# A change to a kernel

A Trainium2 kernel in raw Bass. Each change is traced through the code before it is run; then its result is given, and at the end why.

## The inputs

From the reference program:

~~~python
kernel_name = 'mk_decoder_postln_d1_seqx_r8_cc8c5e'
~~~

The reference program's inputs, by name, type and shape:

~~~text
x: float32 [32, 64, 256]
ctx_2048: float32 [32, 64, 256]
L0_attn_w_project: float32 [768, 256]
L0_attn_w_out: float32 [256, 256]
L0_xattn_Wq: float32 [64, 64]
L0_xattn_bq: float32 [64]
L0_xattn_Wk: float32 [64, 64]
L0_xattn_bk: float32 [64]
L0_xattn_Wv: float32 [64, 64]
L0_xattn_bv: float32 [64]
L0_xattn_Wo: float32 [64, 64]
L0_xattn_bo: float32 [64]
L0_ffn_w1: float32 [1024, 256]
L0_ffn_b1: float32 [1024]
L0_ffn_ln_g: float32 [1024]
L0_ffn_ln_b: float32 [1024]
L0_ffn_w2: float32 [256, 1024]
L0_ffn_b2: float32 [256]
~~~

## The kernel

This version passes the check below. Parts that the changes do not touch are left out, as marked.

~~~python
from contextlib import ExitStack
import numpy as np
import concourse.bass as bass
from concourse import mybir
ALU = mybir.AluOpType
ACT = mybir.ActivationFunctionType
AXL = mybir.AxisListType
F32 = mybir.dt.float32
BF16 = mybir.dt.bfloat16
P = 128
D = 256
NPAIR = 16
SEQ = 64
SH, SD = 16, 16
XH, XC = 8, 8
INNER = 1024
# ... lines 17 to 20 left out
HALF, HH = 64, XH // 2
ROW_M = 6 * XC
K_MAX, K_EXP = ROW_M, ROW_M + 2
XW = ("qA", "qB", "kA", "kB", "v", "o")
# ... lines 25 to 31 stand in the diff
        self.v = 2 * turn + off
        self.p = off % 2
        self.uses = turn + off // 2
        self.ring, self.rounds = off % 3, off // 3
        self.slot, self.laps = off % 4, off // 4
    def plus(self, n):
        return Pair(self.turn, self.off + n)
class Event:
    def __init__(self, sem, steps):
        self.sem, self.steps = sem, steps
    def at(self, pair, step):
        return self.steps * pair.v + step
def build_layer(nc, x, xT, ctx, wpT, woT, xW, xB, rows, w1T, w2T, attn_tables, rotary_tables, out):
    with ExitStack() as outer:
# ... lines 46 to 48 left out
        def bank(name, dt=F32):
            return es.enter_context(nc.psum_tensor(name, [P, 2048 // (2 if dt == BF16 else 4)], dt))
# ... lines 51 to 56 left out
        att_tab = sb("att_tab", [P, P + SEQ + 4])
# ... lines 58 to 70 left out
        row_tab = sb("row_tab", [P, SEQ + D + 3 * INNER])
# ... lines 72 to 75 left out
        wsum, wmean, winv = sb("wsum", [P, 2]), sb("wmean", [P, 2]), sb("winv", [P, 2])
# ... lines 77 to 81 left out
        US = sb("US", [P, 2, D])
        RD = sb("RD", [P, 16])
        AN = sb("AN", [P, 2, 2, SEQ])
# ... lines 85 to 87 left out
        g_b = [bank(f"g_b{n}") for n in range(2)]
        ln1 = event("ln1", 7)
        u_sb, ut_ps, u_nrm = event("u_sb", 2), event("ut_ps", 2), event("u_nrm", 4)
        at_ps, at_sb, xo_ps = event("at_ps"), event("at_sb"), event("xo_ps")
        ln2 = event("ln2", 7)
# ... lines 93 to 95 left out
        X = sb("X", [P, 2, D])
        XT = sb("XT", [P, 2, 2, P])
        C = sb("C", [P, 4, D])
        QK = sb("QK", [P, 4, P])
        KM = sb("KM", [P, 2, 4, P])
        VS = sb("VS", [P, D])
        VM = sb("VM", [P, 2, D])
        smax = sb("smax", [P, SH])
        SP = sb("SP", [P, SH, SEQ])
        ssum, srec = sb("ssum", [P, SH]), sb("srec", [P, SH])
        PT = sb("PT", [P, 8, P])
        AO = sb("AO", [P, 2, P])
        Y1, st1, mv1, rs1 = sb("Y1", [P, D]), sb("st1", [P, 6]), sb("mv1", [P, 2]), sb("rs1", [P, 3])
# ... lines 109 to 112 left out
        KA = sb("KA", [P, 6, HH, D], BF16)
        VA = sb("VA", [P, 2, 2, 2, XH, 32])
        MX = sb("MX", [P, 2, 2, HH, 2])
        MR = sb("MR", [64, P], BF16)
# ... lines 117 to 128 stand in the diff
        qk_ps, qk_sb, km = event("qk_ps"), event("qk_sb"), event("km", 2)
        vs_ps, vs_sb = event("vs_ps"), event("vs_sb", 3)
        crossed = sem("crossed")
        sc_ps, sc_sub = event("sc_ps"), event("sc_sub", 4)
        s_exp, s_sum, s_norm = event("s_exp", 2), event("s_sum", 2), event("s_norm")
        pt_ps, pt_sb = event("pt_ps", 2), event("pt_sb", 2)
        ao_ps, ao_sb, op_ps = event("ao_ps"), event("ao_sb"), event("op_ps")
# ... lines 136 to 146 left out
        s_wabs, s_wtot, s_wq = sem("s_wabs"), sem("s_wtot"), sem("s_wq")
# ... lines 148 to 151 left out
        def wait(eng, ev, pair, step):
            eng.wait_ge(ev.sem, ev.at(pair, step))
        def carry_wait():
            nc.vector.tensor_copy(unused[:], half[:])
        def real(pair):
            return 0 <= pair.v < NPAIR
        def has(pair, back):
            return not isinstance(pair.v, int) or pair.v >= back
        def tile_at(i, n):
            return i.plus(n // 16), n % 16
        def u_transpose(pe, i, b, ps):
            wait(pe, u_sb, i, b + 1)
            for u in range(2):
                for s4 in range(2):
                    q = 2 * u + s4
                    last = nc.tensor.transpose(ps[:, P * q:P * q + P], US[:, s4, P * u:P * u + P], ident)
            last.then_inc(ut_ps.sem, 1)
        def att_transpose(pe, i, ps):
            wait(pe, u_nrm, i, 4)
            for u in range(2):
                last = nc.tensor.transpose(ps[:, P * u:P * u + P], AN[:, u].rearrange("p b c -> p (b c)"), ident)
            last.then_inc(at_ps.sem, 1)
        def x_out_proj(pe, i, ps):
            wait(pe, at_sb, i, 1)
            nc.tensor.matmul(ps[:, 0:D], xw["o"], AT[:, :], start=True, stop=True).then_inc(xo_ps.sem, 1)
        def at_copy(act, i, g):
            wait(act, at_ps, i, 1)
            if has(i, 1):
                wait(act, xo_ps, i.plus(-1), 1)
            nc.scalar.activation(AT[:, :], g_b[g][:, 0:D], ACT.Identity, bias=xb["v"]).then_inc(at_sb.sem, 1)
        def square_sum(act, i):
            wait(act, ln2, i, 7)
            if has(i, 1):
                act.wait_ge(s_sq, i.v)
            nc.scalar.activation(sqs[:].unsqueeze(1), XALL[:, bass.ds(i.v, 1), :], ACT.Square,
                                 accum_out=sumsq[:, bass.ds(i.v, 1)]).then_inc(s_sq, 1)
        def u_norm(dve, i, b, g):
# ... lines 189 to 201 left out
        def norm2_stats(dve, i, g):
# ... lines 203 to 219 left out
        def rstd(pool, ev, i, mv, rs):
            wait(pool, ev, i, 3)
            nc.gpsimd.tensor_tensor(rs[:, 0:1], mv[:, 1:2], epsc[:], ALU.add).then_inc(ev.sem, 1)
            wait(pool, ev, i, 4)
            nc.gpsimd.tensor_tensor(rs[:, 1:2], rs[:, 0:1], half[:], ALU.pow).then_inc(ev.sem, 1)
            wait(pool, ev, i, 5)
            nc.gpsimd.tensor_scalar(rs[:, 2:3], mv[:, 0:1], rs[:, 1:2], -1.0, ALU.mult, ALU.mult).then_inc(ev.sem, 1)
        def bodies(eng, body):
            for k in range(-LEAD, NPAIR):
                body(Pair(0, k))
        @block.sync
        def _(sp):
            def load_x(a):
                if has(a, 2):
                    wait(sp, ln1, a.plus(-2), 1)
                sp.dma_start(X[:, a.p, :], x[bass.ds(a.v, 1)].rearrange("o p d -> (o p) d")).then_inc(ld_x[a.p], 16)
            def load_xT(a):
                if has(a, 2):
                    wait(sp, qk_ps, a.plus(-2), 1)
                    wait(sp, vs_ps, a.plus(-2), 1)
                sp.dma_start(XT[:, a.p], xT[bass.ds(a.v, 1)].rearrange("o p k t -> (o p) k t")).then_inc(ld_xT[a.p], 16)
            def load_c(j):
                if has(j, 4):
                    wait(sp, xv_ps, j.plus(-4), 1)
                    wait(sp, ro_ps["k"], j.plus(-4), 1)
                sp.dma_start(C[:, j.slot, :], ctx[bass.ds(j.v, 1)].rearrange("o p d -> (o p) d")).then_inc(ld_c[j.slot], 16)
            def store_parts(n, j):
                if has(j, 2):
                    sp.wait_ge(expand[n][j.plus(-2).ring], NEXPAND * (j.plus(-2).rounds + 1))
                wait(sp, split[n], j, 5)
                dst = parts_hbm[n][j.p].rearrange("t r x -> r t x")
                for slots, parts in (((0, 2), (0, 2)), ((2, 4), (1, 3))) if n == "q" else (((0, 3), (0, 3)), ((3, 4), (1, 2))):
                    sp.dma_start(dst[:, slice(*slots)], part[n][:, slice(*parts)]).then_inc(stored[n][j.p], 16)
# ... lines 253 to 258 stand in the diff
                    src = parts_hbm[n][j.p].rearrange("t (e c w) x -> e c t (w x)", e=2, c=XC)[e]
                    first = src[:, 0:1].broadcast_to([XC, 3, 2 * HH * D]) if n == "q" else src[:, 0:3]
                    for g, group in enumerate((first, src[:, 1:4])):
                        low = HALF * e + 3 * XC * g
                        sp.dma_start(dst[low:low + 3 * XC, 2 * j.ring:2 * j.ring + 2].rearrange("p b h x -> p (b h x)"),
                                     group).then_inc(expand[n][j.ring], 16)
            def cross_values(a):
                if has(a, 1):
                    wait(sp, ao_ps, a.plus(-1), 1)
                wait(sp, vs_sb, a, 1)
                for b in range(2):
                    src, dst = slice(SEQ * b, SEQ * b + SEQ), slice(SEQ - SEQ * b, 2 * SEQ - SEQ * b)
                    sp.dma_start(VM[dst, b].rearrange("p (j e f) -> p j e f", e=2, f=SD)[:, :, 1 - b],
                                 VS[src, :].rearrange("p (j e f) -> p j e f", e=2, f=SD)[:, :, 1 - b]).then_inc(crossed, 16)
            def max_rows(i, b):
                wait(sp, mt_sb, i, 2 * b + 2)
                for m in range(2):
                    sp.dma_start(QA[ROW_M + m:ROW_M + m + HALF + 1:HALF, 2 * i.ring + b].rearrange("e h (u t) -> e (h u) t", u=2),
                                 MR[32 * m:32 * m + 16, :]).then_inc(mrow[i.ring][b], 16)
            p0, p1, p2, p3 = (Pair(0, a) for a in range(4))
            sp.dma_start(wp[:], wpT.rearrange("(k p) n -> p k n", p=P)).then_inc(ld_wp, 16)
            load_xT(p0)
            sp.dma_start(att_tab[:], attn_tables).then_inc(ld_att, 16)
            load_c(p0)
            sp.dma_start(xw_all[:], xW).then_inc(ld_cross, 16)
            sp.dma_start(xb_all[:], xB).then_inc(ld_cross, 16)
            sp.dma_start(rot_tab[:], rotary_tables).then_inc(ld_cross, 16)
            load_xT(p1)
            load_x(p0)
            sp.dma_start(wout[:], woT.rearrange("(k p) n -> p k n", p=P)).then_inc(ld_cross, 16)
            load_c(p1)
# ... lines 290 to 322 stand in the diff
            last_read = {}
            def use(bank, ev, pair, step):
                if bank.name in last_read:
                    pe.wait_ge(*last_read[bank.name])
# ... lines 327 to 333 stand in the diff
                                                XT[:, a.p, k, :], start=k == 0, stop=k == 1)
# ... lines 335 to 347 stand in the diff
                    wait(pe, km, a, c + 1)
                    for r in range(2):
                        for b in range(2):
                            last = nc.tensor.matmul(g_b[r][SEQ * b:SEQ * b + SEQ, D * c:D * c + D],
                                                    QK[HALF * r:HALF * r + HALF, c, SEQ * b:SEQ * b + SEQ],
                                                    KM[HALF * r:HALF * r + HALF, c, :, SEQ * b:SEQ * b + SEQ],
                                                    start=False, stop=True, skip_group_check=True)
                last.then_inc(sc_ps.sem, 1)
# ... lines 356 to 369 stand in the diff
                for j in range(8):
                    for b in range(2):
                        col = P * (j // 4) + SEQ * b
                        last = nc.tensor.matmul(ps[32 * (j % 4):32 * (j % 4) + 32, col:col + SEQ],
                                                VM[:, b, 32 * j:32 * j + 32], PT[:, j, SEQ * b:SEQ * b + SEQ],
# ... lines 375 to 381 stand in the diff
                last.then_inc(op_ps.sem, 1)
            def rotary_proj(n, bank, j):
                pe.wait_ge(ld_cross, NCROSS)
                if n == "q":
                    wait(pe, ln1, j, 7)
# ... lines 387 to 390 left out
                ps = use(bank, ro_sb[n], j, 2)
                nc.tensor.matmul(ps[:, 0:D], xw[n + "A"], src, start=True, stop=True)
                nc.tensor.matmul(ps[:, D:2 * D], xw[n + "B"], src, start=True, stop=True).then_inc(ro_ps[n].sem, 1)
            def xv_proj(v):
                pe.wait_ge(ld_c[v.slot], 16 * (v.laps + 1))
                ps = use(g_b[1], xv_sb, v, 1)
                for s in range(2):
                    last = nc.tensor.matmul(ps[:, P * s:P * s + P], C[:, v.slot, P * s:P * s + P], xw["v"],
                                            start=True, stop=True)
                last.then_inc(xv_ps.sem, 1)
            def max_ready(i, n):
                if n == 0:
                    pe.wait_ge(expand["q"][i.ring], NEXPAND * (i.rounds + 1))
                    pe.wait_ge(expand["k"][i.ring], NEXPAND * (i.rounds + 1))
# ... lines 405 to 418 left out
            def max_transpose(i, b, g):
                ps = use(g_b[g], mt_sb, i, 2 * b + 2)
                wait(pe, mx_red, i, 8 * b + 8)
                nc.tensor.matmul(ps[0:16, 0:P], MX[:, b].rearrange("p e h u -> p (e h u)"), ident,
                                 start=True, stop=True).then_inc(mt_ps.sem, 1)
            def exp_ready(i, n):
                b = n // 8
                if n % 8 == 0:
                    pe.wait_ge(mrow[i.ring][b], NMROW * (i.rounds + 1))
                if has(i, 1) or n >= 2:
                    pe.wait_ge(e_sb.sem, 16 * i.v + n - 1)
            def exp_head(i, n, k):
                b, s4, sc, low = n // 8, (n // 4) % 2, (n // 2) % 2, HALF * (n % 2)
                h = 2 * s4 + k
                m = nc.tensor.matmul(e_b[n % 2][:, D * k:D * k + D],
                                     KA[low:low + K_EXP, 2 * i.ring + b, h, P * sc:P * sc + P],
                                     QA[low:low + K_EXP, 2 * i.ring + b, h, :], start=True, stop=True)
                if k == 1:
                    m.then_inc(e_ps.sem, 1)
            def pv_quad(i, m):
# ... lines 439 to 449 stand in the diff
            def weight_total(g):
                use(g_b[g], Event(s_wq, 0), Pair(0, 0), 1)
                pe.wait_ge(s_wabs, 2)
                pe.wait_ge(s_late, 4)
                nc.tensor.matmul(g_b[g][:, 0:2], ones[:], wsum[:], start=True, stop=True).then_inc(s_wtot, 1)
            pe.wait_ge(ld_wp, 16)
            pe.wait_ge(s_tab, 2)
            pe.wait_ge(s_init, NINIT)
            def body(i):
                prev, nxt, j, a = i.plus(-1), i.plus(1), i.plus(2), i.plus(3)
                for s in range(16):
# ... lines 461 to 468 left out
                        max_head(ahead, n, 1)
                    if real(i):
# ... lines 471 to 510 stand in the diff
        def _(act):
            def qk_copy(a):
                wait(act, qk_ps, a, 1)
# ... lines 514 to 533 stand in the diff
                for g in range(2):
                    wait(act, pt_ps, a, g + 1)
# ... lines 536 to 547 stand in the diff
                if b == 1 or has(i, 1):
                    act.wait_ge(mrow[before.ring][1 - b], NMROW * (before.rounds + 1))
                nc.scalar.activation(MR[0:16, :], g_b[g][0:16, 0:P], ACT.Copy, scale=-1.0).then_inc(mt_sb.sem, 1)
# ... lines 551 to 556 left out
            def u_copy(i, b):
                wait(act, pv, i, 4 * b + 4)
                if b == 1:
# ... lines 560 to 566 stand in the diff
            def xv_copy(v):
                wait(act, xv_ps, v, 1)
                if has(v, 2):
                    wait(act, pv, v.plus(-2), 8)
                act.wait_ge(s_ones, 1)
                nc.scalar.activation(VA[:, v.p].rearrange("p s b h c -> p (s b) h c")[:, :, :, 0:XC],
                                     g_b[1][:, 0:D].rearrange("p (q h c) -> p q h c", q=4, h=XH),
                                     ACT.Copy).then_inc(xv_sb.sem, 1)
            def weight_sum(k):
                act.wait_ge(ld_ffn, 48)
                nc.scalar.activation((w1q, w2q)[k][:].rearrange("p k n -> p (k n)"), (w1f, w2f)[k][:], ACT.Abs,
                                     accum_out=wsum[:, k:k + 1]).then_inc(s_wabs, 1)
            def weight_round(k):
                act.wait_ge(s_wq, 2)
                act.wait_ge(s_late, 4)
# ... lines 582 to 626 stand in the diff
            wait(pool, qk_sb, a, 1)
            for c in range(2):
                if has(a, 1):
                    wait(pool, sc_ps, a.plus(-1), 1)
                nc.gpsimd.tensor_tensor(KM[:, c], QK[:, 2 + c, :].unsqueeze(1).broadcast_to([P, 4, P]),
                                        kmask.unsqueeze(2).broadcast_to([P, 4, P]), ALU.mult).then_inc(km.sem, 1)
        def self_norm(eng, ops, a):
            wait(eng, s_sum, a, 2)
            ops.tensor_tensor(SP[:], SP[:], srec[:].unsqueeze(2).broadcast_to([P, SH, SEQ]),
                              ALU.mult).then_inc(s_norm.sem, 1)
        def split_parts(eng, ops, n, j):
# ... lines 638 to 640 left out
            ops.tensor_tensor(full[n][:], a, b, ALU.add).then_inc(ev.sem, 1)
            if has(j, 1):
                eng.wait_ge(stored[n][1 - j.p], NSTORE * (j.plus(-1).uses + 1))
            s0, s1, s2 = PART_SLOT[n]
            ops.tensor_tensor(part[n][:, s0, :], a, b, ALU.add).then_inc(ev.sem, 1)
# ... lines 646 to 649 left out
            wait(eng, ev, j, 4)
            ops.tensor_tensor(part[n][:, s2, :], full[n][:], part[n][:, s1, :], ALU.subtract).then_inc(ev.sem, 1)
# ... lines 652 to 665 stand in the diff
                                        smax[:].rearrange("p (c r k) -> p c r k", c=2, r=2)[:, :, r].unsqueeze(3)
                                        .broadcast_to([P, 2, 4, SEQ]), ALU.subtract).then_inc(sc_sub.sem, 1)
            def self_sum(a):
                wait(dve, s_exp, a, 2)
                if has(a, 1):
                    wait(dve, s_norm, a.plus(-1), 1)
                nc.vector.tensor_reduce(ssum[:], SP[:], AXL.X, ALU.add).then_inc(s_sum.sem, 1)
                wait(dve, s_sum, a, 1)
                nc.vector.reciprocal(srec[:], ssum[:]).then_inc(s_sum.sem, 1)
            def norm1_stats(a):
                wait(dve, op_ps, a, 1)
# ... lines 677 to 683 stand in the diff
                nc.vector.bn_aggr(mv1[:], st1[:]).then_inc(ln1.sem, 1)
            def rotate(n, bank, j):
# ... lines 686 to 688 left out
                for m, tab in ((0, cos), (1, sin)):
                    nc.vector.scalar_tensor_tensor(out=rot[n][:, m, :], in0=bank[:, D * m:D * m + D],
                                                   scalar=xb[n + "AB"[m]], in1=tab[:],
                                                   op0=ALU.add, op1=ALU.mult).then_inc(ro_sb[n].sem, 1)
            def max_tile(i, n):
# ... lines 694 to 697 left out
                nc.vector.tensor_reduce(MX[:, b, e, 2 * q:2 * q + 2, u],
                                        mx_b[n % 2][:, :].rearrange("p (e s) -> p e s", e=2),
                                        AXL.X, ALU.max).then_inc(mx_red.sem, 1)
            def mt_low(i, b, g):
                wait(dve, mt_sb, i, 2 * b + 1)
                nc.vector.scalar_tensor_tensor(out=MR[32:48, :], in0=g_b[g][0:16, 0:P], scalar=-1.0, in1=MR[0:16, :],
                                               op0=ALU.mult, op1=ALU.subtract).then_inc(mt_sb.sem, 1)
            def weight_clip(k, step):
# ... lines 706 to 709 left out
                else:
                    dve.wait_ge(s_wclip[k], 1)
# ... lines 712 to 722 stand in the diff
            def body(i):
                prev, nxt, j, a = i.plus(-1), i.plus(1), i.plus(2), i.plus(3)
                for s in range(16):
# ... lines 726 to 761 stand in the diff
            for t, v in ((epsc, EPS), (half, -0.5)):
                nc.gpsimd.memset(t[:], v).then_inc(s_init, 1)
            nc.gpsimd.memset(VM[:], 0.0).then_inc(s_init, 1)
            nc.gpsimd.memset(VA[:], 1.0).then_inc(s_ones, 1)
            for t, v in ((ones, 1.0), (halves, -0.5), (rnd, ROUND), (nrnd, -ROUND)):
# ... lines 767 to 772 stand in the diff
                    rstd(pool, ln1, j, mv1, rs1)
                if real(a):
# ... lines 775 to 787 stand in the diff
        qf, qb, qt_ps, qt_sb = event("qf"), event("qb"), event("qt_ps"), event("qt_sb")
        f_ps, f_sb, silu = event("f_ps"), event("f_sb"), event("silu")
        def at(i, n):
            return isinstance(i.v, int) and i.v == n
        def bodies1(eng, body):
            for t in range(5):
                body(Pair(0, t), [t - k >= 0 for k in range(4)])
            with eng.Fori(0, 5) as turn:
                body(Pair(turn, 5), [True] * 4)
                body(Pair(turn, 6), [True] * 4)
            for t in range(15, 19):
                body(Pair(0, t), [t - k < NPAIR for k in range(4)])
# ... lines 800 to 804 left out
        YB = sb("YB", [P, 2, INNER])
        t_b = [bank(f"t_b{n}", BF16) for n in range(2)]
        f_b = [es.enter_context(nc.psum_tensor(f"f_b{n}", [P, INNER], F32)) for n in range(2)]
# ... lines 808 to 1146 left out
~~~

## The check

Each version is built for the chip and then run in the instruction-level simulator with its race detector on. The run must end, and the outputs must be finite and agree with the reference within bounds. A version can fail by a data race, a semaphore race, a deadlock, NaN or inf, wrong values, a read of memory that it has not written, or a refusal by the build. The simulator fills memory that was never written with NaN and refuses most reads of bytes that still belong to an earlier tile. The race detector takes semaphore waits and drains, with what follows from them, as order. Queue order serves between TensorE's matmuls and transposes, except in the row-tile case below; on another engine it does not order a compute instruction's write after an earlier compute instruction's read, whatever the distance. It also counts as data races, when nothing orders them, two engines on one PSUM bank and 32-partition quadrant, reads included; two matmuls from different row tiles of one tiling mode into one bank and quadrant; and two Pool instructions in which different Q7 cores both read or both write the same 16 partitions, the cores being counted from each operand's start partition. A wait on an engine's compute instruction covers its earlier compute instructions. Most reads of SBUF or PSUM bytes last written under another tensor's name are refused, padding included.

## Change 1, to the kernel above

~~~diff
--- before.py
+++ after.py
@@ -25,7 +25,7 @@
 XBIAS = ("qA", "qB", "kA", "kB", "v", "o")
 ROTATED = XBIAS[0:4]
 AHEAD = 14
-LEAD = 4
+LEAD = 1
 class Pair:
     def __init__(self, turn, off):
         self.turn, self.off = turn, off
@@ -117,12 +117,13 @@
         PB = sb("PB", [P, 4, 2, D])
         mx_b = [bank(f"mx_b{n}") for n in range(2)]
         e_b = [bank(f"e_b{n}") for n in range(2)]
-        u_b = [bank(f"u_b{n}") for n in range(2)]
+        u_b = bank("u_b")
+        g_b.append(bank("g_b2"))
         ld_wp, ld_att, ld_cross, ld_ffn = sem("ld_wp"), sem("ld_att"), sem("ld_cross"), sem("ld_ffn")
         s_init, s_pad, s_tab = sem("s_init"), sem("s_pad"), sem("s_tab")
         NCROSS = 16 * 4
         s_ones, s_late = sem("s_ones"), sem("s_late")
-        NINIT, NPAD = 3, 2
+        NINIT, NPAD = 3, 6
         ld_x = [sem(f"ld_x{p}") for p in range(2)]
         ld_xT = [sem(f"ld_xT{p}") for p in range(2)]
         ld_c = [sem(f"ld_c{p}") for p in range(4)]
@@ -253,6 +254,8 @@
             def expand_rows(n, j):
                 if has(j, 3):
                     wait(sp, e_ps, j.plus(-3), 16)
+                elif n == "k":
+                    sp.wait_ge(s_pad, 2 * j.ring + 2)
                 sp.wait_ge(stored[n][j.p], NSTORE * (j.uses + 1))
                 dst = {"q": QA, "k": KA}[n]
                 for e in range(2):
@@ -290,33 +293,45 @@
             load_x(p1)
             load_c(p2)
             load_c(p3)
-            sp.wait_ge(s_pad, NPAD)
+            def prologue():
+                cross_values(p0)
+                store_parts("k", p0)
+                expand_rows("k", p0)
+                cross_values(p1)
+                load_x(p2)
+                load_xT(p2)
+                store_parts("q", p0)
+                expand_rows("q", p0)
+                load_xT(p3)
+                sp.dma_start(row_tab[:], rows.rearrange("(a n) -> a n", a=1).broadcast_to([P, SEQ + D + 3 * INNER])).then_inc(ld_ffn, 16)
+                store_parts("k", p1)
+                expand_rows("k", p1)
             def body(i):
-                j, a = i.plus(2), i.plus(3)
-                if real(j):
-                    expand_rows("k", j)
+                nxt, j, a = i.plus(1), i.plus(2), i.plus(3)
+                if i.v >= 1 and real(a):
+                    load_c(a)
                 if real(i):
                     max_rows(i, 1)
+                if real(a):
+                    cross_values(a)
                 if real(j):
                     store_parts("q", j)
+                if real(nxt):
+                    max_rows(nxt, 0)
+                if real(j):
                     expand_rows("q", j)
-                if i.v >= -3 and real(i.plus(5)):
+                if real(i.plus(4)):
+                    load_x(i.plus(4))
+                if real(a):
+                    store_parts("k", a)
+                if real(i.plus(5)):
                     load_xT(i.plus(5))
-                if i.v >= -2 and real(i.plus(4)):
-                    load_x(i.plus(4))
-                if i.v >= 0 and real(i.plus(4)):
-                    load_c(i.plus(4))
-                if i.v == -3:
-                    sp.dma_start(row_tab[:], rows.rearrange("(a n) -> a n", a=1).broadcast_to([P, SEQ + D + 3 * INNER])).then_inc(ld_ffn, 16)
                 if i.v == 0:
                     sp.dma_start(w1f[:].rearrange("p (k n) -> p k n", k=2), w1T.rearrange("(k p) n -> p k n", p=P)).then_inc(ld_ffn, 16)
                     sp.dma_start(w2f[:].rearrange("p (k n) -> p k n", k=8), w2T.rearrange("(k p) n -> p k n", p=P)).then_inc(ld_ffn, 16)
-                if real(i.plus(1)):
-                    max_rows(i.plus(1), 0)
                 if real(a):
-                    store_parts("k", a)
-                if real(i.plus(4)):
-                    cross_values(i.plus(4))
+                    expand_rows("k", a)
+            prologue()
             bodies(sp, body)
         @block.tensor
         def _(pe):
@@ -327,7 +342,8 @@
                 last_read[bank.name] = (ev.sem, ev.at(pair, step))
                 return bank
             def qk_proj(a):
-                ps = use(g_b[1], qk_sb, a, 1)
+                pe.wait_ge(ld_xT[a.p], 16 * (a.uses + 1))
+                ps = use(g_b[2], qk_sb, a, 1)
                 for c in range(4):
                     for k in range(2):
                         last = nc.tensor.matmul(ps[:, P * c:P * c + P], wp[:, k, P * c:P * c + P],
@@ -335,13 +351,13 @@
                 last.then_inc(qk_ps.sem, 1)
             def v_proj(a):
                 pe.wait_ge(ld_xT[a.p], 16 * (a.uses + 1))
-                ps = use(g_b[1], vs_sb, a, 3)
+                ps = use(g_b[0], vs_sb, a, 3)
                 for k in range(2):
                     last = nc.tensor.matmul(ps[:, 0:D], XT[:, a.p, k, :], wp[:, k, 2 * D:3 * D], start=k == 0, stop=k == 1)
                 last.then_inc(vs_ps.sem, 1)
             def scores(a):
                 for r in range(2):
-                    ps = use(g_b[r], sc_sub, a, 2 * r + 2)
+                    ps = use(g_b[r], sc_sub, a, 4 - r)
                     nc.tensor.matmul(ps[:, :], identb[:], maskb[:].rearrange("p h s -> p (h s)"),
                                      start=True, stop=False, skip_group_check=True)
                 for c in range(2):
@@ -356,14 +372,14 @@
             def transpose_p(a):
                 wait(pe, s_norm, a, 1)
                 for g in range(2):
-                    ps = use(g_b[1 - g], pt_sb, a, g + 1)
+                    ps = use(g_b[2 - g], pt_sb, a, g + 1)
                     for j in range(4):
                         h = 2 * (4 * g + j)
                         last = nc.tensor.transpose(ps[:, P * j:P * j + P],
                                                    SP[:, h:h + 2, :].rearrange("p h s -> p (h s)"), ident)
                     last.then_inc(pt_ps.sem, 1)
             def self_pv(a):
-                ps = use(g_b[1], ao_sb, a, 1)
+                ps = use(g_b[2], ao_sb, a, 1)
                 wait(pe, pt_sb, a, 2)
                 wait(pe, vs_sb, a, 3)
                 pe.wait_ge(crossed, 32 * (a.v + 1))
@@ -375,7 +391,7 @@
                                                 start=True, stop=True)
                 last.then_inc(ao_ps.sem, 1)
             def out_proj(a):
-                ps = use(g_b[0], ln1, a, 1)
+                ps = use(g_b[1], ln1, a, 1)
                 wait(pe, ao_sb, a, 1)
                 for c in range(2):
                     last = nc.tensor.matmul(ps[:, 0:D], AO[:, c, :], wout[:, c, :], start=c == 0, stop=c == 1)
@@ -439,11 +455,13 @@
                 b, s4, sc = m // 4, (m // 2) % 2, m % 2
                 if m % 4 == 0:
                     wait(pe, xv_sb, i, 1)
-                    if has(i, 1):
-                        wait(pe, u_sb, i.plus(-1), b + 1)
+                    if b == 1:
+                        wait(pe, u_sb, i, 1)
+                    elif has(i, 1):
+                        wait(pe, u_sb, i.plus(-1), 2)
                 wait(pe, e_sb, i, 2 * m + 2)
                 for j in range(4):
-                    last = nc.tensor.matmul(u_b[b][32 * j:32 * j + 32, D * s4:D * s4 + D],
+                    last = nc.tensor.matmul(u_b[32 * j:32 * j + 32, D * s4:D * s4 + D],
                                             VA[:, i.p, sc, b, 4 * s4 + j, :], PB[:, (2 * m + j % 2) % 4, j // 2, :],
                                             start=sc == 0, stop=sc == 1)
                 last.then_inc(pv.sem, 1)
@@ -471,40 +489,59 @@
                         exp_head(i, s, 1)
                     if s == 0 and real(prev):
                         pv_quad(prev, 7)
-                    if s == 0 and real(j):
-                        out_proj(j)
                     if s == 1 and real(a):
                         qk_proj(a)
-                    if s == 2 and real(prev):
-                        u_transpose(pe, prev, 1, use(g_b[0], u_nrm, prev, 4))
                     if s == 2 and real(i):
-                        max_transpose(i, 1, 1)
-                    if s == 3 and real(j):
-                        rotary_proj("q", g_b[0], j)
-                    if s == 4 and real(prev):
-                        att_transpose(pe, prev, use(g_b[1], at_sb, prev, 1))
-                    if s == 5 and real(a):
+                        max_transpose(i, 1, 0)
+                    if s == 2 and real(j):
+                        rotary_proj("q", g_b[1], j)
+                    if s == 3 and real(prev):
+                        u_transpose(pe, prev, 1, use(g_b[2], u_nrm, prev, 4))
+                    if s == 4 and real(a):
                         scores(a)
-                    if s == 7 and real(prev):
-                        x_out_proj(pe, prev, use(g_b[0], ln2, prev, 1))
+                    if s == 5 and real(prev):
+                        att_transpose(pe, prev, use(g_b[2], at_sb, prev, 1))
+                    if s == 7 and real(nxt):
+                        xv_proj(nxt)
+                    if s == 9 and real(a):
+                        rotary_proj("k", g_b[2], a)
+                    if s == 9 and real(prev):
+                        x_out_proj(pe, prev, use(g_b[1], ln2, prev, 1))
                     if s == 10 and real(nxt):
-                        max_transpose(nxt, 0, 1)
-                    if s == 10 and real(a):
-                        rotary_proj("k", g_b[0], a)
-                    if s == 12 and real(i):
-                        u_transpose(pe, i, 0, use(g_b[0], u_nrm, i, 2))
-                    if s == 12 and real(nxt):
-                        xv_proj(nxt)
+                        max_transpose(nxt, 0, 0)
+                    if s == 12 and real(i.plus(4)):
+                        v_proj(i.plus(4))
+                    if s == 12 and real(a):
+                        transpose_p(a)
+                    if s == 13 and real(i):
+                        u_transpose(pe, i, 0, use(g_b[1], u_nrm, i, 2))
                     if s == 13 and real(a):
-                        transpose_p(a)
+                        self_pv(a)
                     if s == 13 and i.v == 13:
-                        weight_total(1)
-                    if s == 14 and real(a):
-                        self_pv(a)
-                    if s == 15 and real(i.plus(4)):
-                        v_proj(i.plus(4))
+                        weight_total(2)
+                    if s == 15 and real(a):
+                        out_proj(a)
                     if s and s % 2 == 0 and real(i):
                         pv_quad(i, s // 2 - 1)
+            def prologue():
+                p0, p1, p2 = (Pair(0, n) for n in range(3))
+                v_proj(p0)
+                qk_proj(p0)
+                rotary_proj("k", g_b[2], p0)
+                scores(p0)
+                qk_proj(p1)
+                transpose_p(p0)
+                self_pv(p0)
+                v_proj(p1)
+                out_proj(p0)
+                scores(p1)
+                rotary_proj("q", g_b[2], p0)
+                rotary_proj("k", g_b[2], p1)
+                transpose_p(p1)
+                self_pv(p1)
+                out_proj(p1)
+                v_proj(p2)
+            prologue()
             bodies(pe, body)
             pv_quad(Pair(0, NPAIR - 1), 7)
         @block.scalar
@@ -514,20 +551,20 @@
                 if has(a, 1):
                     wait(act, sc_ps, a.plus(-1), 1)
                     wait(act, km, a.plus(-1), 2)
-                nc.scalar.activation(QK[:].rearrange("p c t -> p (c t)"), g_b[1][:, :], ACT.Copy).then_inc(qk_sb.sem, 1)
+                nc.scalar.activation(QK[:].rearrange("p c t -> p (c t)"), g_b[2][:, :], ACT.Copy).then_inc(qk_sb.sem, 1)
             def v_copy(a):
                 wait(act, vs_ps, a, 1)
                 if has(a, 1):
                     act.wait_ge(crossed, 32 * a.v)
                     wait(act, ao_ps, a.plus(-1), 1)
-                nc.scalar.activation(VS[:], g_b[1][:, 0:D], ACT.Copy).then_inc(vs_sb.sem, 1)
+                nc.scalar.activation(VS[:], g_b[0][:, 0:D], ACT.Copy).then_inc(vs_sb.sem, 1)
                 for b in range(2):
                     rows = slice(SEQ * b, SEQ * b + SEQ)
                     nc.scalar.activation(VM[rows, b].rearrange("p (j e f) -> p j e f", e=2, f=SD)[:, :, b],
-                                         g_b[1][rows, 0:D].rearrange("p (j e f) -> p j e f", e=2, f=SD)[:, :, b],
+                                         g_b[0][rows, 0:D].rearrange("p (j e f) -> p j e f", e=2, f=SD)[:, :, b],
                                          ACT.Copy).then_inc(vs_sb.sem, 1)
             def self_exp(a, r):
-                wait(act, sc_sub, a, 2 * r + 2)
+                wait(act, sc_sub, a, 4 - r)
                 part_r = SP[:].rearrange("p (c r k) s -> p c r (k s)", c=2, r=2)[:, :, r]
                 nc.scalar.activation(part_r, part_r, ACT.Exp, scale=SD ** -0.5).then_inc(s_exp.sem, 1)
             def pt_copy(a):
@@ -536,12 +573,12 @@
                     if has(a, 1):
                         wait(act, ao_ps, a.plus(-1), 1)
                     nc.scalar.activation(PT[:, 4 * g:4 * g + 4, :].rearrange("p j t -> p (j t)"),
-                                         g_b[1 - g][:, :], ACT.Copy).then_inc(pt_sb.sem, 1)
+                                         g_b[2 - g][:, :], ACT.Copy).then_inc(pt_sb.sem, 1)
             def ao_copy(a):
                 wait(act, ao_ps, a, 1)
                 if has(a, 1):
                     wait(act, op_ps, a.plus(-1), 1)
-                nc.scalar.activation(AO[:].rearrange("p c t -> p (c t)"), g_b[1][:, 0:D], ACT.Copy).then_inc(ao_sb.sem, 1)
+                nc.scalar.activation(AO[:].rearrange("p c t -> p (c t)"), g_b[2][:, 0:D], ACT.Copy).then_inc(ao_sb.sem, 1)
             def mt_copy(i, b, g):
                 wait(act, mt_ps, i, b + 1)
                 before = i.plus(b - 1)
@@ -560,7 +597,7 @@
                     wait(act, ut_ps, i, 1)
                 elif has(i, 1):
                     wait(act, ut_ps, i.plus(-1), 2)
-                nc.scalar.activation(US[:].rearrange("p s t -> p (s t)"), u_b[b][:, :], ACT.Copy).then_inc(u_sb.sem, 1)
+                nc.scalar.activation(US[:].rearrange("p s t -> p (s t)"), u_b[:, :], ACT.Copy).then_inc(u_sb.sem, 1)
             def norm1(a):
                 wait(act, ln1, a, 6)
                 nc.scalar.activation(XALL[:, a.v, :], Y1[:], ACT.Identity, bias=rs1[:, 2:3], scale=rs1[:, 1:2]).then_inc(ln1.sem, 1)
@@ -582,45 +619,61 @@
                 nc.scalar.activation((w1f, w2f)[k][:], (w1f, w2f)[k][:], ACT.Identity, bias=rnd[:],
                                      scale=winv[:, k:k + 1]).then_inc(s_wround, 1)
             act.wait_ge(s_init, NINIT)
+            def prologue():
+                p0, p1, p2 = (Pair(0, n) for n in range(3))
+                v_copy(p0)
+                qk_copy(p0)
+                self_exp(p0, 1)
+                self_exp(p0, 0)
+                qk_copy(p1)
+                pt_copy(p0)
+                ao_copy(p0)
+                v_copy(p1)
+                self_exp(p1, 1)
+                self_exp(p1, 0)
+                norm1(p0)
+                pt_copy(p1)
+                ao_copy(p1)
+                v_copy(p2)
             def body(i):
-                prev, nxt, a = i.plus(-1), i.plus(1), i.plus(3)
+                prev, nxt, j, a = i.plus(-1), i.plus(1), i.plus(2), i.plus(3)
                 for s in range(16):
                     if real(i):
                         exp_tile(i, s)
                     if s == 0 and real(prev):
                         u_copy(prev, 1)
-                    if s == 1 and real(a):
+                    if s == 0 and real(j):
+                        norm1(j)
+                    if s == 0 and real(a):
                         qk_copy(a)
-                    if s == 2 and real(i):
-                        mt_copy(i, 1, 1)
-                    if s == 2 and real(i.plus(2)):
-                        norm1(i.plus(2))
-                    if s == 4 and real(prev):
-                        at_copy(act, prev, 1)
+                    if s == 1 and real(i):
+                        mt_copy(i, 1, 0)
+                    if s == 5 and real(prev):
+                        at_copy(act, prev, 2)
+                    if s == 7 and real(nxt):
+                        xv_copy(nxt)
                     if s == 7 and real(a):
+                        self_exp(a, 1)
                         self_exp(a, 0)
-                    if s == 9 and real(a):
-                        self_exp(a, 1)
-                    if s == 10 and real(i):
+                    if s == 8 and real(i):
                         u_copy(i, 0)
-                    if s == 10 and real(nxt):
-                        mt_copy(nxt, 0, 1)
-                    if s == 11 and real(prev):
+                    if s == 9 and real(nxt):
+                        mt_copy(nxt, 0, 0)
+                    if s == 12 and real(a):
+                        pt_copy(a)
+                    if s == 13 and real(prev):
                         norm2(act, prev)
-                    if s == 12 and real(nxt):
-                        xv_copy(nxt)
                     if s == 13 and real(a):
-                        pt_copy(a)
-                    if s == 14 and real(a):
                         ao_copy(a)
-                    if s == 14 and real(prev):
-                        square_sum(act, prev)
                     if s == 15 and real(i.plus(4)):
                         v_copy(i.plus(4))
+                    if s == 15 and real(prev):
+                        square_sum(act, prev)
                     if i.v == 13 and s in (7, 9):
                         weight_sum((s - 7) // 2)
                     if i.v == 14 and s in (1, 3):
                         weight_round((s - 1) // 2)
+            prologue()
             bodies(act, body)
             u_copy(Pair(0, NPAIR - 1), 1)
         def k_mask(pool, a):
@@ -652,14 +705,14 @@
         @block.vector
         def _(dve):
             def row_max(a, r):
-                if r == 0:
+                if r == 1:
                     wait(dve, sc_ps, a, 1)
                 nc.vector.tensor_reduce(smax[:].rearrange("p (c r k) -> p c r k", c=2, r=2)[:, :, r],
                                         g_b[r][:, :].rearrange("p (c k s) -> p c k s", c=2, s=SEQ),
                                         AXL.X, ALU.max).then_inc(sc_sub.sem, 1)
             def minus_max(a, r):
-                wait(dve, sc_sub, a, 2 * r + 1)
-                if r == 0 and has(a, 1):
+                wait(dve, sc_sub, a, 2 - r)
+                if r == 1 and has(a, 1):
                     wait(dve, pt_ps, a.plus(-1), 2)
                 nc.vector.tensor_tensor(SP[:].rearrange("p (c r k) s -> p c r k s", c=2, r=2)[:, :, r],
                                         g_b[r][:, :].rearrange("p (c k s) -> p c k s", c=2, s=SEQ),
@@ -677,7 +730,7 @@
                 dve.wait_ge(ld_x[a.p], 16 * (a.uses + 1))
                 if has(a, 1):
                     wait(dve, ln1, a.plus(-1), 7)
-                nc.vector.tensor_tensor(Y1[:], g_b[0][:, 0:D], X[:, a.p, :], ALU.add).then_inc(ln1.sem, 1)
+                nc.vector.tensor_tensor(Y1[:], g_b[1][:, 0:D], X[:, a.p, :], ALU.add).then_inc(ln1.sem, 1)
                 wait(dve, ln1, a, 1)
                 nc.vector.bn_stats(st1[:], Y1[:]).then_inc(ln1.sem, 1)
                 wait(dve, ln1, a, 2)
@@ -712,11 +765,13 @@
                     nc.vector.tensor_scalar(q[:].rearrange("p k n -> p (k n)"), w[:], -1.0, None, ALU.max).then_inc(s_wclip[k], 1)
             def weight_scale():
                 dve.wait_ge(s_wtot, 1)
-                nc.vector.tensor_scalar(wmean[:], g_b[1][:, 0:2], 1.0 / (D * INNER), 1e-5, ALU.mult, ALU.max).then_inc(s_wq, 1)
+                nc.vector.tensor_scalar(wmean[:], g_b[2][:, 0:2], 1.0 / (D * INNER), 1e-5, ALU.mult, ALU.max).then_inc(s_wq, 1)
                 dve.wait_ge(s_wq, 1)
                 nc.vector.reciprocal(winv[:], wmean[:]).then_inc(s_wq, 1)
-            for e in range(2):
-                nc.vector.memset(KA[HALF * e + 32:HALF * e + 64].rearrange("p a h t -> p (a h t)"), 1.0).then_inc(s_pad, 1)
+            def ones_rows(r):
+                for e in range(2):
+                    nc.vector.memset(KA[HALF * e + 32:HALF * e + 64, 2 * r:2 * r + 2].rearrange("p a h t -> p (a h t)"),
+                                     1.0).then_inc(s_pad, 1)
             dve.wait_ge(ld_att, 16)
             nc.vector.tensor_copy(identb[:], ident).then_inc(s_tab, 1)
             nc.vector.tensor_copy(maskb[:], mask.unsqueeze(1).broadcast_to([P, 8, SEQ])).then_inc(s_tab, 1)
@@ -726,36 +781,59 @@
                     ahead, n = tile_at(i, s + AHEAD)
                     if real(ahead):
                         max_tile(ahead, n)
-                    if s == 0 and real(j):
-                        norm1_stats(j)
-                    if s == 2 and real(prev):
-                        u_norm(dve, prev, 1, 0)
-                    if s == 3 and real(i):
-                        mt_low(i, 1, 1)
-                    if s == 3 and real(j):
-                        rotate("q", g_b[0], j)
-                    if s in (5, 7) and real(a):
-                        row_max(a, (s - 5) // 2)
-                    if s in (6, 8) and real(a):
-                        minus_max(a, (s - 6) // 2)
-                    if s == 9 and real(prev):
-                        norm2_stats(dve, prev, 0)
+                    if s == 2 and real(i):
+                        mt_low(i, 1, 0)
+                    if s == 2 and real(j):
+                        rotate("q", g_b[1], j)
+                    if s == 3 and real(prev):
+                        u_norm(dve, prev, 1, 2)
+                    if s == 4 and real(a):
+                        row_max(a, 1)
+                        row_max(a, 0)
+                        minus_max(a, 1)
+                    if s == 7 and real(a):
+                        minus_max(a, 0)
+                    if s == 9 and real(a):
+                        self_sum(a)
+                    if s == 10 and real(nxt):
+                        mt_low(nxt, 0, 0)
                     if s == 10 and real(a):
-                        self_sum(a)
-                    if s == 11 and real(nxt):
-                        mt_low(nxt, 0, 1)
-                    if s == 11 and real(a):
-                        rotate("k", g_b[0], a)
-                    if s == 12 and real(i):
-                        u_norm(dve, i, 0, 0)
+                        rotate("k", g_b[2], a)
+                    if s == 10 and real(prev):
+                        norm2_stats(dve, prev, 1)
+                    if s == 13 and real(i):
+                        u_norm(dve, i, 0, 1)
                     if s == 14 and real(prev):
                         norm2_max(dve, prev)
+                    if s == 15 and real(a):
+                        norm1_stats(a)
                     if s == 14 and i.v == 13:
                         weight_scale()
                     if s in (5, 9) and i.v == 14:
                         weight_clip(0, s // 4 - 1)
                     if s in (3, 7) and i.v == 15:
                         weight_clip(1, s // 4)
+            def prologue():
+                p0, p1 = Pair(0, 0), Pair(0, 1)
+                ones_rows(0)
+                row_max(p0, 1)
+                row_max(p0, 0)
+                rotate("k", g_b[2], p0)
+                minus_max(p0, 1)
+                minus_max(p0, 0)
+                ones_rows(1)
+                self_sum(p0)
+                norm1_stats(p0)
+                row_max(p1, 1)
+                row_max(p1, 0)
+                minus_max(p1, 1)
+                minus_max(p1, 0)
+                rotate("q", g_b[2], p0)
+                self_sum(p1)
+                rotate("k", g_b[2], p1)
+                ones_rows(2)
+                norm1_stats(p1)
+            prologue()
             bodies(dve, body)
         @block.gpsimd
         def _(pool):
@@ -767,6 +845,16 @@
                 nc.gpsimd.memset(t[:], v).then_inc(s_late, 1)
             pool.wait_ge(ld_att, 16)
             pool.wait_ge(s_init, NINIT)
+            def prologue():
+                p0, p1 = Pair(0, 0), Pair(0, 1)
+                k_mask(pool, p0)
+                split_parts(pool, nc.gpsimd, "k", p0)
+                self_norm(pool, nc.gpsimd, p0)
+                k_mask(pool, p1)
+                rstd(pool, ln1, p0, mv1, rs1)
+                split_parts(pool, nc.gpsimd, "q", p0)
+                self_norm(pool, nc.gpsimd, p1)
+                split_parts(pool, nc.gpsimd, "k", p1)
             def body(i):
                 prev, j, a = i.plus(-1), i.plus(2), i.plus(3)
                 if real(j):
@@ -775,13 +863,16 @@
                     k_mask(pool, a)
                 if real(j):
                     split_parts(pool, nc.gpsimd, "q", j)
+                if real(a):
+                    self_norm(pool, nc.gpsimd, a)
                 if real(prev):
                     rstd(pool, ln2, prev, mv2, rs2)
                 if real(a):
-                    self_norm(pool, nc.gpsimd, a)
                     split_parts(pool, nc.gpsimd, "k", a)
+            prologue()
             bodies(pool, body)
         phase_a.close()
+        g_b.pop()
         es = outer
         H = sb("H", [P, NPAIR, INNER])
         s_st, s_pow = sem("s_st"), sem("s_pow")
~~~

### Trace

1. Hunks in order.
- `LEAD` 4 to 1: bodies run from k=-1.
- `u_b` becomes one bank and `g_b` gains `g_b2`; `NPAD` 2 to 6.
- `expand_rows` gains a `s_pad` wait.
- Sync gets a prologue and a reordered body; the wait on `s_pad` before it goes.
- Tensor: `qk_proj` moves to `g_b[2]` with a new `ld_xT` wait, `v_proj` to `g_b[0]`; `scores`, `transpose_p`, `self_pv`, `out_proj`, `pv_quad` change banks or steps; new prologue and slots.
- Scalar: copies follow the banks, plus a prologue.
- Vector: `row_max`/`minus_max` order reversed, `ones_rows` per ring, prologue.
- Pool: prologue, and `self_norm` earlier.
- After `phase_a.close()`, `g_b.pop()`.

2. Does PSUM hold it? Phase A: `g_b` 2, `mx_b` 2, `e_b` 2, `u_b` 1, `g_b2` 1, eight banks. Later: `g_b` 2, `t_b` 2, `f_b` 2×2 banks, eight. This matches the eight banks the Trainium skill's PSUM page gives.

3. Is every pair handled once? Prologue covers pairs 0 and 1 of qk, scores, self_pv, out_proj, and `v_proj` 0..2. Body -1 has a=2, j=1, nxt=0, i+4=3: `qk_proj(2)`, `v_proj(3)`, `rotary_proj("q",1)`, `norm1(1)`. Prologue `norm1(p0)` and `rstd(p0)` precede. Body 12 handles a=15, body 13 j=15. Loads: xT 0..3 then i+5=4; x 0..2 then i+4=3; c 0..3 then a=4 at i=1. `max_tile` starts at s=2 of body -1 with pair 0. No gap or repeat.

4. KA pad. `ones_rows(r)` writes partitions 32..63 and 96..127 of slots 2r, 2r+1, two increments each. Expansion writes 0..47 of each half, overlapping 32..47. `sp.wait_ge(s_pad, 2 * j.ring + 2)` gives 2, 4, 6 for k of pairs 0, 1, 2. Rows 48 and 49 keep 1.0. Tensor waits on `expand["k"]`, which follows. Q writes another tensor, so the removed wait leaves nothing open. VM's memset is third in `s_init`, which Scalar awaits before any `vs_sb`.

5. Do score steps still match? Order: `row_max` 1 (step 1), `row_max` 0 (2), `minus_max` 1 (3), `minus_max` 0 (4). `minus_max` waits 2-r, `self_exp` 4-r, `use(g_b[r], sc_sub, a, 4 - r)`: all agree. For smax, can `row_max` of p1 overwrite before `minus_max` of p0 has read? It waits `sc_ps` p1; before those scores, `v_proj(p1)` waited sc_sub p0 step 4 through `g_b[0]`. In the body `max_transpose(nxt,0,0)` makes that wait. Closed.

6. Bank order in a body.
- g0: max_transpose(i,1) s2, scores s4, max_transpose(nxt,0) s10, v_proj s12.
- g1: rotary q s2, scores s4, xv s7, x_out s9, transpose_p second half s12, u_transpose(i,0) s13, out_proj s15.
- g2: qk s1, u_transpose(prev,1) s3, att s5, rotary k s9, transpose_p first half s12, self_pv s13.

Each goes through `use`, which waits for the previous reader's last step. Readers match: `mt_copy`/`mt_low` 0, `rotate("q", g_b[1])`, `u_norm` 2 then 1, `at_copy` 2, `xv_copy` `g_b[1]`, `norm2_stats` 1, `rotate("k", g_b[2])`, `pt_copy` `2 - g`, `norm1_stats` `g_b[1]`. `weight_total(2)` and `weight_scale` share g2.

7. One `u_b`: `pv_quad` m=4 of pair i writes after `wait(pe, u_sb, i, 1)`; m=0 after `u_sb` of i-1 step 2. `u_copy(i,0)` needs pv step 4, given by quad 3 at Tensor s=8, which needs e_sb 8; Scalar reaches that copy after tile 8. Quad 4 at s=10 follows it. The `start` at s4=1 clears bits over the bank's quadrant, but s4=0 is already complete, and the skill's PSUM page says data stays. No cycle.

8. Prologue deadlock? Tensor: `rotary k p0` waits qk_sb p0; `scores(p0)` waits vs_sb 3 and km from Pool. Vector does row_max before rotate k, and scores are issued without needing rotate. `qk_proj(p1)` waits ro_sb k p0; Vector reaches it after two row_max. `transpose_p(p0)` needs s_norm: Pool does k_mask, split k (ro_sb ready), self_norm; self_sum comes after both exps. `self_pv(p0)` needs crossed 32, the first Sync act. `scores(p1)`: g0 waits `v_copy(p1)`, which waits crossed 32 and ao_ps p0; g1 waits ln1 p0 step 1; km p1 follows `k_mask(p1)`. `rotary q p0` needs ln1 p0 step 7: Scalar `norm1(p0)` stands after `self_exp(p1,0)`, which needs minus_max p1, earlier on Vector than `rotate("q")`. `v_proj(p2)` needs `load_xT(p2)`, behind `cross_values(p1)` and ln1 p0 step 1, both met. `v_copy(p2)` needs crossed 64 and ao_ps p1. It runs through.

9. Body deadlock at middle i=5. Scalar s0: `qk_copy(8)` waits Tensor s1, which needs e_sb only up to the previous body. `norm1(7)` waits Pool's first `rstd`, fed by Vector s15 of body 4. Scalar s7 `xv_copy(6)` waits g1 scores' sc_sub 3, Vector s4; self_exp then waits Vector s7. Scalar s9 `mt_copy(6,0)` waits Tensor s10, whose exp needs e_sb 16·5+9, already given by tile 8. Pool self_norm waits Vector s9, then rstd waits s10. Scalar s13 norm2 follows. Tensor s13 needs pt_sb from Scalar s12. Sync: max_rows(5,1) at s2, cross_values(8), store q 7, max_rows(6,0) at s10, then loads; expand k 8 waits e_ps of 5 at 16, while next needed is max_rows(6,1) in body 6. No circle.

10. Semaphore sharing. `load_xT(a+2)` waits qk_ps and vs_ps of a, both after Tensor's waits, so `ld_xT` counts do not mix. `crossed` rises by 32 per pair, and the next pair's DMAs wait vs_sb, whose `v_copy` waited the previous 32. `expand` on a ring waits e_ps of j-3. `s_pad` has one incrementing engine. Clean.

11. Same-engine overwrites. `full` and `part` on Pool: between split k p0 and p1, `rstd` waits on ln1 steps Pool itself raises, covering its earlier reads. Y1 waits ln1 step 7. KM, QK, PT, AO keep their waits. Waits inside `rotate`, `u_norm`, `max_tile`, and the start of the later phase, are left out; their arguments fit the new banks.

12. Weighing: no fault followed. The riskiest new access is the second half of each pair accumulating into the single `u_b`, closed by `wait(pe, u_sb, i, 1)`. The remaining doubt lies in unprinted lines. The forecast is a pass.

Verdict before the run: it passes the check (chance of passing: 77 in 100).

### Result

The version passed the check. It also gave the right result on a Trainium2 chip.

## Why change 1 passed

A near version deadlocked:

~~~text
DeadlockException: Deadlock detected!
simulate(): machine quiescent with 56 timeline(s) still parked — deadlock:
  core 0 I-4601: parked on SemWait { wait: SyncWait { sync_type: semaphore, id: 134, ant_name: Some("sc_sub"), wait_mode: sem_ge_imm, wait_value: Some(7), wait_reg: None }, receive_overhead_ns: 8 }
  core 0 I-6135: parked on SemWait { wait: SyncWait { sync_type: semaphore, id: 133, ant_name: Some("sc_ps"), wait_mode: sem_ge_imm, wait_value: Some(2), wait_reg: None }, receive_overhead_ns: 7 }
[cut]
~~~

From that version to this one:

~~~diff
--- before.py
+++ after.py
@@ -824,7 +824,7 @@
                 ones_rows(1)
                 self_sum(p0)
+                norm1_stats(p0)
                 row_max(p1, 1)
                 row_max(p1, 0)
-                norm1_stats(p0)
                 minus_max(p1, 1)
                 minus_max(p1, 0)
~~~

The place most likely to break is Vector's prologue order against bank `g_b[1]`. `out_proj(p0)` fills it with `use(g_b[1], ln1, a, 1)`, so the next user, `scores(p1)`, must wait for `ln1` to reach 7·0 + 1 = 1. Only the first instruction of `norm1_stats(p0)` raises that. In this version `norm1_stats(p0)` stands before `row_max(p1, 1)`, so Tensor is freed before Vector waits for `scores(p1)`.

The near version put `norm1_stats(p0)` after both `row_max(p1, ...)` calls. There `row_max(p1, 1)` waits for `sc_ps` of pair 1, which is the printed wait on `sc_ps` 2 (I-6135, likely this one). `scores(p1)` waits for `ln1`, which Vector would raise only behind that wait: a circle of two engines. The printed `sc_sub` 7 is 4·1 + 3, likely Scalar's `self_exp(p1, 1)`, a follower. Tensor's own wait is not among the two printed; it follows from the code.

The rule comes from the code: `use` makes a bank's next writer wait for its last reader, and here that reader must precede Vector's wait on the writer. The message confirms the hang. The passing version also gave the right result on a chip; the near version on a chip is not run.

The trace in hindsight. Step 8 decided it: it found that in `scores(p1)` "g1 waits ln1 p0 step 1". It left a gap there, however. It never placed `norm1_stats(p0)` in Vector's order ahead of `row_max(p1, 1)`. Its "both met" is said of what `load_xT(p2)` stands behind on Sync, and there too it took `ln1` p0 step 1 as reached without placing its source. That placement is exactly where the near version differs.

The recounts hold: eight PSUM banks, `s_pad` 2, 4, 6, `sc_sub` 3 and 4, and e_sb 16·5 + 9 = 89. Step 11 rests partly on left-out lines, as it says; step 9 also depends on the unprinted part of Tensor's body. The pass settles those for this run.

To carry over. When a prologue is hand-ordered across engines that share rotating PSUM banks, find for each bank's next writer the engine that does the last read, and check that this read stands ahead of any wait on that writer's result in the reading engine's own order.
